# A change to a kernel

A Trainium2 kernel in raw Bass. Each change is traced through the code before it is run; then its result is given, and at the end why.

## The inputs

The reference program's inputs, by name, type and shape:

~~~text
x: float32 [3125, 128]
src: int32 [100000]
dst: int32 [100000]
edge_type_8: int32 [100000]
edge_weight1: float32 [100000, 1]
L0_gnn_W1l: float32 [128, 128]
L0_gnn_b1: float32 [128]
L0_gnn_W1r: float32 [128, 128]
L0_gnn_W2l: float32 [128, 128]
L0_gnn_b2: float32 [128]
L0_gnn_W2r: float32 [128, 128]
L1_gnn_q_w0: float32 [128, 128]
L1_gnn_q_b0: float32 [128]
L1_gnn_k_w0: float32 [128, 128]
L1_gnn_k_b0: float32 [128]
L1_gnn_v_w0: float32 [128, 128]
L1_gnn_v_b0: float32 [128]
L1_gnn_s_w0: float32 [128, 128]
L1_gnn_s_b0: float32 [128]
L1_gnn_q_w1: float32 [128, 128]
L1_gnn_q_b1: float32 [128]
L1_gnn_k_w1: float32 [128, 128]
L1_gnn_k_b1: float32 [128]
L1_gnn_v_w1: float32 [128, 128]
L1_gnn_v_b1: float32 [128]
L1_gnn_s_w1: float32 [128, 128]
L1_gnn_s_b1: float32 [128]
L2_gnn_Wq: float32 [128, 128]
L2_gnn_bq: float32 [128]
L2_gnn_Wk: float32 [128, 128]
L2_gnn_bk: float32 [128]
L2_gnn_Wv: float32 [128, 128]
L2_gnn_bv: float32 [128]
L2_gnn_Wo: float32 [128, 128]
L2_gnn_bo: float32 [128]
L2_gnn_edge_bias: float32 [8, 8]
L2_gnn_W1: float32 [128, 128]
L2_gnn_b1: float32 [128]
L2_gnn_W2: float32 [128, 128]
L2_gnn_b2: float32 [128]
L2_gnn_g1: float32 [128]
L2_gnn_be1: float32 [128]
L2_gnn_g2: float32 [128]
L2_gnn_be2: float32 [128]
L3_gnn_W1: float32 [128, 128]
L3_gnn_b1: float32 [128]
L3_gnn_W2: float32 [128, 128]
L3_gnn_b2: float32 [128]
~~~

## The kernel

This version passes the check below. Parts that the changes do not touch are left out, as marked.

~~~python
from contextlib import ExitStack
import concourse.bass as bass
from concourse import mybir
F32 = mybir.dt.float32
BF16 = mybir.dt.bfloat16
F8 = mybir.dt.float8e4
I32 = mybir.dt.int32
U8 = mybir.dt.uint8
ALU = mybir.AluOpType
ACT = mybir.ActivationFunctionType
AX = mybir.AxisListType
P = 128
N = 3125
E = 100000
D = 128
HEADS = 8
CH = D // HEADS
TYPES = 8
NB = 25
NX = N // NB
NP = P
NODES = NP * NB
EVEN = 112
GROUP = 14
GROUPS = 56
RING = 3
OUT = 2
LOOPS = GROUPS // RING
# ... lines 29 to 34 stand in the diff
CHUNKS = 784
SPANS = GROUPS // SHARE
MOVES = SHARE + 1
STEPS = GROUP * GROUPS
# ... lines 39 to 41 left out
LO = 64
HI = NODES // LO
AW = D + 2 * HEADS
# ... lines 45 to 50 stand in the diff
NEG = -1.0e30
SCALE = CH ** -0.5
EPS = 1e-5
SUM, ATT, MAX = "sum", "att", "max"
KINDS = [SUM, SUM, ATT, ATT, ATT, MAX, MAX]
PASSES = len(KINDS)
# ... lines 57 to 68 left out
def in_stages(phase, after=0):
# ... lines 70 to 74 left out
def out_last(phase, after=0):
# ... lines 76 to 80 left out
def ordered(phase, order, after=0):
# ... lines 82 to 85 left out
def job_plan():
    plan, at, done, by_vector, taken = {}, 0, [], [], {False: 0, True: 0}
# ... lines 88 to 100 left out
def gnn_kernel(nc, A):
    JOB, TAKEN, BY_VECTOR = job_plan()
    MARK = {}
    NORM = {}
    def job_end(name, b):
        first, n = JOB[name, b]
        return TAKEN[first + n - 1]
    ctx = ExitStack()
    with ctx:
        def sb(name, shape, dt=F32):
            return ctx.enter_context(nc.sbuf_tensor(name, shape, dt))
        def sem(name):
            return ctx.enter_context(nc.semaphore(name))
        def dram(name, shape, dt=F32):
            return nc.dram_tensor(name, shape, dt, kind="Internal").ap()
# ... lines 116 to 119 left out
        rows[MAX] = rows[SUM]
        dst_unsorted = dram("dst_unsorted", [EPAD], I32)
# ... lines 122 to 134 stand in the diff
        H = sb("H", [P, NB, D])
        KEEP = sb("KEEP", [P, NB * D])
        src_i = sb("src_i", [P, STEPS], I32)
        dst_i = sb("dst_i", [P, STEPS], I32)
        flags = sb("flags", [P, GROUPS, GROUP + 1])
        bias = sb("bias", [P, STEPS, HEADS])
        W = sb("W", [P, 20, D])
        brow3 = sb("brow3", [3, LINEAR, D], BF16)
        affine = sb("affine", [P, 4, D])
        ebias = sb("ebias", [P, TYPES, HEADS])
        ident = sb("ident", [P, P])
        upper = sb("upper", [HI, HI])
        ones_bf = sb("ones_bf", [3, P], BF16)
        lo_iota = sb("lo_iota", [P, LO])
        lo_iota_i = sb("lo_iota_i", [P, LO], I32)
        part_i = sb("part_i", [P, 1], I32)
        head_i = sb("head_i", [P, 1], I32)
# ... lines 152 to 164 stand in the diff
        chunk_i = sb("chunk_i", [P, SPANS], I32)
        chunk_bit = sb("chunk_bit", [P, 2, SPANS], I32)
# ... lines 167 to 172 left out
        before = sb("before", [P, 1], I32)
# ... lines 174 to 178 left out
        tails = sb("tails", [P, 3, D])
# ... lines 180 to 193 left out
        rinv = sb("rinv", [P, NB])
        rden = sb("rden", [P, NB, HEADS])
# ... lines 196 to 201 stand in the diff
        last_rows = arena[0:NP, 0:NB * AW]
        kvq = arena[0:NP, NB * AW:NB * AW + QBUF * PER_BANK * 3 * D].rearrange(
# ... lines 204 to 217 left out
        other = arena[:, 8 * STEPS:9 * STEPS]
        edges_back = arena[:, 0:4 * STEPS].bitcast(I32).rearrange("p (t c) -> p t c", c=4)
# ... lines 220 to 225 stand in the diff
        GD, GS = GROUP * D, (GROUP + 1) * D
        far_q = {k: (KEEP[:, 0:GD] if k == 4 else H[:, 0:GROUP, :].rearrange("p j f -> p (j f)"))
# ... lines 228 to 232 left out
        typef = work[:, NB * P:NB * P + STEPS]
        type_i = work[:, 6 * STEPS:7 * STEPS].bitcast(I32)
# ... lines 235 to 240 stand in the diff
            return a.rearrange("p (f t) -> p f t", t=GROUP + 1)[:, :, t]
        banks_ps = ctx.enter_context(nc.psum_tensor("banks_ps", [P, 4 * 512], F32))
        bank = [banks_ps[:, b * 512:(b + 1) * 512] for b in range(4)]
# ... lines 244 to 254 stand in the diff
        s_edges = sem("edges_loaded")
        s_weights = sem("weights_loaded")
        s_parts = sem("bias_parts_laid")
        s_const = sem("constants_made")
# ... lines 259 to 261 left out
        s_vec = sem("vec_done")
        s_pe = sem("pe_jobs")
        s_act = sem("act_jobs")
# ... lines 265 to 268 left out
        s_norm = sem("norm_scaled")
        s_table = sem("tables_stored")
# ... lines 271 to 287 left out
        s_store = [sem(f"rows_stored{o}") for o in range(OUT)]
        s_agg = sem("agg_groups")
        s_spread = sem("rows_spread")
        s_att = sem("att_steps")
        s_weigh = sem("weights_exped")
        s_rows = sem("att_rows_laid")
        s_hot = sem("hots_made")
        s_hist = sem("hist_groups")
        s_bias = sem("bias_steps")
        s_off = sem("offsets_summed")
# ... lines 298 to 303 stand in the diff
        s_head = sem("heads_landed")
        s_hexp = sem("head_exps")
        s_patch = sem("heads_stored")
        s_node = [sem(f"node_rows_landed{b}") for b in range(NBLK)]
# ... lines 308 to 315 stand in the diff
            return att_number(k) * (MOVES * SPANS) + g // SHARE * MOVES + 2 + g % SHARE
        def stored(k, g):
            return 16 * (k * (GROUPS // OUT) + g // OUT)
        def scanned(k, g):
            return sum(KINDS[j] != ATT for j in range(k)) * GROUPS + g + 1
        def per_att(k, each):
            return sum(each(j) for j in range(k) if KINDS[j] == ATT) * GROUPS
        A_STEPS = {k: 6 + (k == 4) for k in range(PASSES)}
        B_STEPS = 3
# ... lines 325 to 328 left out
        def after_a(k, g, i):
            first = A_STEPS[k] * g + B_STEPS * (g - 1)
            if isinstance(g, int) and g == 0:
                first = 0
# ... lines 333 to 355 left out
        def table_count(k):
            return 16 * NBLK * sum(KINDS[j] != ATT for j in range(k + 1))
        def kvq_stores(b):
            return 2
        def kvq_count(k, b):
            mine = range(b % QBUF, NBLK, QBUF)
            return 16 * (att_number(k) * sum(kvq_stores(i) for i in mine) + sum(kvq_stores(i) for i in mine if i <= b))
# ... lines 363 to 369 stand in the diff
            done = [0]
            def step(ins, mark=None):
                done[0] += 1
                ins.then_inc(s_vec, 1)
                v.wait_ge(s_vec, done[0])
                if mark:
                    MARK[mark] = done[0]
# ... lines 377 to 385 left out
            def moments(name, src, b):
                b0, b1 = BLOCKS[b]
                for i in range(b0, b1):
                    ins = v.bn_stats(bn_st[0:NP, i, :], src[0:NP, i, :])
                step(ins)
                for i in range(b0, b1):
                    ins = v.bn_aggr(mean_var[0:NP, i, :], bn_st[0:NP, i, :])
# ... lines 393 to 396 left out
            def rectified(src, dst, b):
                for i in range(*BLOCKS[b]):
                    ins = v.tensor_scalar(dst[0:NP, i, :], src[0:NP, i, :], mean_var[0:NP, i, 0:1], 0.0,
# ... lines 400 to 405 left out
            def mapped(name, src, dst, b, row, more, mark=None):
                for i in range(*BLOCKS[b]):
                    ins = v.scalar_tensor_tensor(src[0:NP, i, :], src[0:NP, i, :], mean_var[0:NP, i, 0:1],
# ... lines 409 to 411 left out
                for i in range(*BLOCKS[b]):
                    ins = v.scalar_tensor_tensor(dst[0:NP, i, :], src[0:NP, i, :], rinv[0:NP, i:i + 1], more(i),
                                                 ALU.mult, ALU.add)
                step(ins, mark)
            RANK_FIRST, RANK_EACH = 5, 2 + 3 * (STEPS // SEVERAL)
            def rank_edges():
# ... lines 418 to 439 left out
                first = RANK_FIRST + P * RANK_EACH
# ... lines 441 to 467 left out
            for stage, b in in_stages("start"):
                if stage == 0:
# ... lines 470 to 472 left out
                    moments("h0", XR, b)
# ... lines 474 to 480 stand in the diff
            step(v.tensor_copy(small[:, 0:1], before[:, :]))
# ... lines 482 to 486 left out
            step(v.tensor_scalar(unsorted_i[:, :], flag_ps[:, 301:302], 0.0, None, ALU.is_gt), "order")
            unsorted = v.value_load(unsorted_i[0:1, 0:1], min_val=0, max_val=1)
# ... lines 489 to 495 stand in the diff
            step(v.tensor_tensor(equal[:, 1:STEPS], dstf[:, 1:STEPS], dstf[:, 0:STEPS - 1], ALU.is_equal))
# ... lines 497 to 532 left out
            step(v.tensor_copy(iota_ps, lo_iota[:, :]))
            def plain_group(k, g):
# ... lines 535 to 551 stand in the diff
                                iota_ps[:, 0:width].unsqueeze(1).to_broadcast([P, GROUP, width]),
                                ALU.is_equal).then_inc(s_hot, 1)
            def edge_bias(g, part):
                first = g * GROUP
                g3 = g * 3
                ready(s_bias, g3 + part)
# ... lines 558 to 569 stand in the diff
            def part_a(k, g):
                s, b, first = g % RING, g % 2, g * GROUP
                n = 0
                def chain(ins):
                    nonlocal n
                    n += 1
                    ins.then_inc(s_att, 1)
# ... lines 577 to 597 left out
            def move_on(k, g):
                rows3, span = window[:, g // SHARE % 2, :, :], g // SHARE
                at = window_moved(k, g)
# ... lines 601 to 684 left out
            def finish_setup():
                v.wait_ge(s_far, 1)
                step(v.tensor_scalar(slow_i[:, :], flag_ps[:, 300:301], 0.0, None, ALU.is_gt))
                step(v.tensor_scalar(small[:, 6:7], flag_ps[:, 300:301], 0.0, None, ALU.is_equal))
                step(v.tensor_scalar(late[:, :], work[:, 5 * STEPS:6 * STEPS], 0.0, small[:, 6:7], ALU.is_gt, ALU.mult),
                     "windows")
                step(v.tensor_copy(typef, type_i[:, :]))
                v.wait_ge(s_flagT, 1)
                step(v.tensor_copy(whole[:, :], flag_ps[:, 0:P]))
# ... lines 694 to 705 stand in the diff
                    step(v.tensor_scalar(brow[:, bi[name], :], brow[:, bi[name], :], SCALE, None, ALU.mult))
                parts = brow3[0:1, :, :], brow_low[:, 0, :, :], brow_low[:, 1, :, :]
                rest = brow[:, 0:LINEAR, :]
                for i, part in enumerate(parts):
                    step(v.tensor_copy(part, rest), "biases")
                    if i < 2:
                        step(v.tensor_tensor(brow_rest, rest, part, ALU.subtract))
# ... lines 713 to 725 stand in the diff
                    part_a(k, 0)
                    for g in range(GROUPS):
# ... lines 728 to 736 left out
            def fence_flags():
                step(v.tensor_scalar(flags[:, :, :], flags[:, :, :], -1.0, -NEG, ALU.add, ALU.mult), "fences")
# ... lines 739 to 744 stand in the diff
                step(v.tensor_tensor_scan(end_sb[:, :], hist_tmp[:, :], deg_sb[:, :], 0.0, ALU.mult, ALU.add),
                     "row_totals")
# ... lines 747 to 779 left out
            def projected(k, name, b, n_w):
# ... lines 781 to 786 left out
                for i in range(b0, b1):
                    j = JOB[name, b][0] + i - b0
                    ps = bank[j % 4][0:NP, :]
# ... lines 790 to 911 left out
        def _(act):
# ... lines 913 to 1023 left out
            def run_pass(k):
# ... lines 1025 to 1028 left out
                        near_pass(k)
                    return
# ... lines 1031 to 1047 stand in the diff
                act.wait_ge(s_vec, MARK[f"head_in{k}"])
                act.activation(head_w[:, 1:3, :], head_w[:, 1:3, :], ACT.Exp).then_inc(s_hexp, 1)
# ... lines 1050 to 1056 left out
            act.wait_ge(s_vec, MARK["flags"])
# ... lines 1058 to 1127 left out
        def _(pe):
# ... lines 1129 to 1132 left out
            def turn(name, b, src):
                b0, b1 = BLOCKS[b]
                ps = open_bank(JOB[name, b][0])
                for i in range(b0, b1):
                    ins = pe.transpose(ps[:, (i - b0) * NP:(i - b0 + 1) * NP], src[0:NP, i, 0:D], ident[0:NP, 0:NP])
                ins.then_inc(s_pe, 1)
            def linear(name, b, xt, w_at, xt_name, b_at=None):
                b0, b1 = BLOCKS[b]
                ps = open_bank(JOB[name, b][0])[0:NP, 0:(b1 - b0) * D]
# ... lines 1142 to 1145 left out
                for i in range(b0, b1):
                    ins = pe.matmul(ps[:, (i - b0) * D:(i - b0 + 1) * D], xt[:, i * NP:(i + 1) * NP], W[:, w_at, :],
                                    start=b_at is None, stop=b_at is None or i == b1 - 1)
                ins.then_inc(s_pe, 1)
            def project(name, b, w_at, n_w, xt_name):
                b0, b1 = BLOCKS[b]
                pe.wait_ge(s_act, job_end(xt_name, b))
                for i in range(b0, b1):
                    ps = open_bank(JOB[name, b][0] + i - b0)
                    pe.matmul(ps[0:NP, 0:n_w * D], aT[:, i * NP:(i + 1) * NP], W[:, w_at:w_at + n_w, :],
                              start=True, stop=True).then_inc(s_pe, 1)
            def carry_turns(k):
                n = 3 if KINDS[k] == ATT else 1
                if KINDS[k] == ATT:
                    pe.wait_ge(s_vec, MARK[f"tails{k}"])
# ... lines 1161 to 1173 stand in the diff
                    ins = pe.matmul(hist_ps[0:PAIR * HI, 0:PAIR * LO],
                                    hot_hi[:, g % 2, j:j + PAIR, :].rearrange("p j n -> p (j n)"),
                                    hot_lo[:, g % 2, j:j + PAIR, :].rearrange("p j n -> p (j n)"),
                                    start=False, stop=False, skip_group_check=True)
                ins.then_inc(s_hist, 1)
            def join_pairs():
                pe.wait_ge(s_vec, MARK["pairs"])
                for i in range(PAIR):
# ... lines 1182 to 1188 stand in the diff
                    turn("T_h0", b, H)
            pe.wait_ge(s_vec, MARK["disorder"])
            pe.matmul(flag_ps[:, 301:302], carT[:, 1, :], small[:, 9:10], start=True, stop=True).then_inc(s_order, 1)
            pe.wait_ge(s_vec, MARK["whole"])
            pe.matmul(flag_ps[:, P:2 * P], tails[:, 1, :], ident[:, :], start=True, stop=True)
            pe.matmul(flag_ps[:, 0:P], tails[:, 0, :], ident[:, :], start=True, stop=True).then_inc(s_flagT, 1)
            pe.wait_ge(s_vec, MARK["far"])
# ... lines 1196 to 1203 stand in the diff
            pe.wait_ge(s_vec, MARK["row_totals"])
            pe.matmul(flag_ps[0:HI, 256:257], upper[:, :], end_sb[:, LO - 1:LO], start=True, stop=True)\
                .then_inc(s_off, 1)
            carry_turns(0)
            pe.wait_ge(s_vec, MARK["biases"])
# ... lines 1209 to 1211 left out
            for stage, b in in_stages("sage1"):
                if stage == 0:
                    pe.wait_ge(s_vec, MARK[f"agg0_{b}"])
                    turn("T_agg0", b, node_rows(0))
                elif stage == 1:
                    linear("lin0", b, aT, wi["L0_gnn_W1l"], "T_agg0")
# ... lines 1218 to 1223 stand in the diff
            for stage, b in in_stages("sage2"):
                if stage == 0:
                    pe.wait_ge(s_vec, MARK[f"agg1_{b}"])
# ... lines 1227 to 1229 left out
                elif stage == 4:
                    pe.wait_ge(s_norm, NORM["in2", b])
# ... lines 1232 to 1249 left out
            for stage, b in in_stages("graph"):
                if stage == 0:
                    pe.wait_ge(s_vec, MARK[f"att4_{b}"])
# ... lines 1253 to 1255 left out
                elif stage == 4:
                    pe.wait_ge(s_vec, MARK[f"ffn4_{b}"])
                    turn("T_ffn4", b, T2)
                elif stage == 5:
                    b0, b1 = BLOCKS[b]
                    ps = open_bank(JOB["up4", b][0])
                    pe.wait_ge(s_act, job_end("T_ffn4", b))
                    pe.matmul(ps[:, 0:(b1 - b0) * NP], W[:, wi["L2_gnn_W1"], :], KEEP[:, b0 * NP:b1 * NP],
# ... lines 1264 to 1269 stand in the diff
                    pe.wait_ge(s_vec, MARK[f"z5_{b}"])
# ... lines 1271 to 1276 stand in the diff
                    pe.wait_ge(s_vec, MARK[f"z6_{b}"])
# ... lines 1278 to 1281 left out
        def _(sp):
# ... lines 1283 to 1286 left out
            sp.dma_start(XR[NX:NP, :, :], by_part(A["x"])[0:NP - NX, :, :]).then_inc(s_spare, 16)
# ... lines 1288 to 1301 left out
            for b, (b0, b1) in enumerate(BLOCKS):
                sp.wait_ge(s_norm, NORM["h0", b])
                sp.dma_start(block_of(table[0], b), H[0:NP, b0:b1, :]).then_inc(s_table, 16)
            for i, n in enumerate(W_ORDER):
                sp.dma_start(W[:, i, :], A[n]).then_inc(s_weights, 16)
            for i, n in enumerate(B_ORDER):
                sp.dma_start(brow[:, i, :], A[n].unsqueeze(0)).then_inc(s_weights, 16)
            for i, n in enumerate(AFFINE):
                sp.dma_start(affine[:, i, :], A[n].partition_broadcast(P)).then_inc(s_weights, 16)
# ... lines 1311 to 1313 left out
            sp.dma_start(colb[:, :], A["L2_gnn_b1"].unsqueeze(1), allow_slow_non_contiguous=True)\
                .then_inc(s_weights, 16)
# ... lines 1316 to 1321 stand in the diff
                    else:
# ... lines 1323 to 1328 stand in the diff
                    .then_inc(s_brow, 16)
            def store_kvq(k, name):
                for b, (b0, b1) in enumerate(BLOCKS):
# ... lines 1332 to 1334 left out
                    sp.wait_ge(s_evict, job_end(name, b))
                    sp.dma_start(block_of(table[k], b), rows3[:, :, 0:2 * D]).then_inc(done, 16)
                    sp.dma_start(block_of(qtable[k], b), queries).then_inc(done, 16)
                for b in range(NBLK - QBUF, NBLK):
                    sp.wait_ge(s_kvq[b % QBUF], kvq_count(k, b))
                pairs = bass.AP(qtable[k].tensor, 0, [[CHUNK * D, CHUNKS], [1, QROWS * D]])
                sp.dma_start(qchunks[k], pairs).then_inc(s_chunks, 16)
# ... lines 1342 to 1370 left out
            for b, (b0, b1) in enumerate(BLOCKS):
                sp.wait_ge(s_norm, NORM["h5", b])
                sp.dma_start(block_of(table[5], b), H[0:NP, b0:b1, :]).then_inc(s_table, 16)
# ... lines 1374 to 1376 left out
            for b, (b0, b1) in enumerate(BLOCKS):
                sp.wait_ge(s_vec, MARK[f"result_{b}"])
                for p0, p1 in ((0, EVEN), (EVEN, NX)):
                    sp.dma_start(block_of(A["out"], b)[p0:p1, :, :], XR[p0:p1, b0:b1, :]).then_inc(s_out, 16)
            sp.wait_ge(s_out, 32 * NBLK)
# ... lines 1382 to 1387 stand in the diff
            pool.memset(ident[:, :], 0.0).then_inc(s_zero, 1)
            pool.memset(upper[:, :], 1.0).then_inc(s_zero, 1)
            pool.wait_ge(s_zero, 2)
            pool.affine_select(out=ident[:, :], in_=ident[:, :], compare_op=ALU.not_equal, fill=1.0, base=0,
                               pattern=[[-1, P]], channel_multiplier=1).then_inc(s_const, 1)
            pool.affine_select(out=upper[:, :], in_=upper[:, :], compare_op=ALU.is_gt, fill=0.0, base=0,
                               pattern=[[1, HI]], channel_multiplier=-1).then_inc(s_const, 1)
# ... lines 1395 to 1410 left out
            def run_pass(k):
# ... lines 1412 to 1414 left out
                else:
                    pool.wait_ge(s_table, table_count(k))
                if KINDS[k] != ATT:
# ... lines 1418 to 1424 stand in the diff
                with pool.If(slow > 0):
# ... lines 1426 to 1432 left out
                with pool.Else():
                    for g in range(GROUPS):
                        s, first = g % RING, g * GROUP
# ... lines 1436 to 1460 left out
            def place_edges():
                first, each = 5, 2 + 3 * (STEPS // SEVERAL)
# ... lines 1463 to 1465 left out
                with pool.Fori(1, P) as j:
                    pool.wait_ge(s_rank, j * each + first)
# ... lines 1468 to 1475 left out
                by_place = sorted_edges.rearrange("(p t) c -> p t c", t=STEPS)
# ... lines 1477 to 1483 stand in the diff
                place_edges()
            run_pass(0)
            fetch_nodes(0)
            pool.wait_ge(s_vec, MARK["windows"])
# ... lines 1488 to 1509 left out
~~~

## The check

Each version is built for the chip and then run in the instruction-level simulator with its race detector on. The run must end, and the outputs must be finite and agree with the reference within bounds. A version can fail by a data race, a semaphore race, a deadlock, NaN or inf, wrong values, a read of memory that it has not written, or a refusal by the build. The simulator fills memory that was never written with NaN and refuses most reads of bytes that still belong to an earlier tile.

## Change 1, to the kernel above

~~~diff
--- before.py
+++ after.py
@@ -29,6 +29,11 @@
 SPAN = GROUP
 SEVERAL = 28
 PAIR = 2
+PIECES = 5
+PICKS = {0: 2, 1: 3, 5: 3, 6: 3}
+PICK_FROM = 2
+KEPT = 3
+MADE = {0: [0, 1], 1: [2]}
 SHARE = 4
 CHUNK = 4
 QROWS = 2 * CHUNK
@@ -45,6 +50,7 @@
 PER_BANK = 4
 BLOCKS = [(b, min(b + PER_BANK, NB)) for b in range(0, NB, PER_BANK)]
 NBLK = len(BLOCKS)
+PIECE = NB // PIECES
 QBUF = 3
 LINEAR = 6
 BIASES = 17
@@ -122,13 +128,15 @@
         sorted_edges = dram("sorted_edges", [EPAD, 4], I32)
         node_info = dram("node_info", [2, HI * LO])
         bias_rows = dram("bias_rows", [BIASES * D])
+        kept_hots = dram("kept_hots", [(GROUPS - PICK_FROM) * KEPT, P, NB * P], F8)
         WINDOW_AT = RING * GROUP * 2 * D
         arena = sb("arena", [P, WINDOW_AT + 2 * QROWS * D])
         ring = arena[:, 0:RING * GROUP * 2 * D].rearrange("p (s j w) -> p s j w", s=RING, j=GROUP)
         window = arena[:, WINDOW_AT:WINDOW_AT + 2 * QROWS * D].rearrange("p (s r f) -> p s r f", s=2, r=QROWS)
         ring_plain = arena[:, 0:RING * GROUP * D].rearrange("p (s j w) -> p s j w", s=RING, j=GROUP)
         outs = sb("outs", [P, OUT * GROUP * AW])
-        out_plain = outs[:, 0:OUT * GROUP * D].rearrange("p (s j w) -> p s j w", s=OUT, j=GROUP)
+        out_plain = outs[:, 0:GROUP * D].rearrange("p (j w) -> p j w", j=GROUP)
+        sums_plain = outs[:, GROUP * D:(2 * GROUP + 1) * D]
         out_att = outs[:, :].rearrange("p (s j w) -> p s j w", s=OUT, j=GROUP)
         work = sb("work", [P, 8192])
         XR = sb("XR", [P, NB, D])
@@ -152,13 +160,20 @@
         zero_bf = sb("zero_bf", [P, PAIR * LO], BF16)
         bias_row = sb("bias_row", [P, 4 * D])
         near_idx = sb("near_idx", [P, RING, 2, GROUP], I32)
-        LO_AT = RING * GROUP * D
-        HI_AT = LO_AT + GROUP * LO
-        hot_lo = arena[:, LO_AT:HI_AT].bitcast(BF16).rearrange("p (b j n) -> p b j n", b=2, j=GROUP)
-        hot_hi = arena[:, HI_AT:HI_AT + GROUP * HI].bitcast(BF16).rearrange("p (b j n) -> p b j n", b=2, j=GROUP)
-        DECAY_AT, SUMS_AT = HI_AT + GROUP * HI, HI_AT + GROUP * HI + (GROUP + 1) * D
-        decay_plain = arena[:, DECAY_AT:SUMS_AT]
-        sums_plain = arena[:, SUMS_AT:SUMS_AT + (GROUP + 1) * D]
+        DECAY_AT = RING * GROUP * D
+        decay_plain = arena[:, DECAY_AT:DECAY_AT + (GROUP + 1) * D]
+        SOURCE_AT = DECAY_AT + (GROUP + 1) * D
+        pick_src = arena[:, SOURCE_AT:SOURCE_AT + 2 * P].rearrange("p (u n) -> p u n", u=2)
+        pick_tile = arena[:, SOURCE_AT + 2 * P:SOURCE_AT + 4 * P].bitcast(BF16).rearrange(
+            "p (b u e) -> p b u e", b=2, u=2)
+        TABLE_AT = WINDOW_AT + 2 * QROWS * D - 3 * NB * D // 2
+        parts3 = arena[:, TABLE_AT:TABLE_AT + 3 * NB * D // 2].bitcast(BF16).rearrange(
+            "p (a i f) -> p a i f", a=3, f=D)
+        h_flat = H[:, :, :].rearrange("p i f -> p (i f)")
+        tile_no = h_flat[:, 0:NB * P // 2].bitcast(BF16).rearrange("p (i e) -> p i e", e=P)
+        hot_small = h_flat[:, NB * P // 2:NB * P].bitcast(F8).rearrange("p (u n) -> p u n", u=2)
+        tile_base = sb("tile_base", [P, 1])
+        first_i = sb("first_i", [P, 1], I32)
         late = sb("late", [P, STEPS], U8)
         next_on = sb("next_on", [P, GROUPS], U8)
         chunk_on = sb("chunk_on", [P, 2, SPANS], U8)
@@ -196,6 +211,8 @@
         UA = sb("UA", [P, 2, 2, HEADS, GROUP + 1])
         MLS = sb("MLS", [P, RING, 2, HEADS, GROUP + 1])
         MS, LS = MLS[:, :, 0, :, :], MLS[:, :, 1, :, :]
+        hot_hi = MLS[:, :, :, :, :].rearrange("p s a h t -> p (s a h t)")[:, 0:GROUP * HI].bitcast(BF16).rearrange(
+            "p (b j n) -> p b j n", b=2, j=GROUP)
         fences = sb("fences", [P, 2, HEADS, GROUP + 1])
         DE = sb("DE", [P, 2, 2, HEADS, GROUP])
         LD = sb("LD", [P, 2, HEADS, GROUP + 1])
@@ -220,6 +237,8 @@
         MORE_AT = NB * P + STEPS + GROUP * TYPES * (1 + HEADS)
         bias_flat = bias[:, :, :].rearrange("p t h -> p (t h)")
         brow = bias_flat[0:1, NB * P:NB * P + 17 * D].rearrange("p (i f) -> p i f", f=D)
+        ROWS_AT = NB * P + 17 * D
+        hot_lo = bias_flat[:, ROWS_AT:ROWS_AT + GROUP * LO].bitcast(BF16).rearrange("p (b j n) -> p b j n", b=2, j=GROUP)
         LOW_AT = NB * P + STEPS
         brow_low = work[0:1, LOW_AT:LOW_AT + LINEAR * D].bitcast(BF16).rearrange("p (a i f) -> p a i f", a=2, f=D)
         brow_rest = work[0:1, LOW_AT + LINEAR * D:LOW_AT + 2 * LINEAR * D].rearrange("p (i f) -> p i f", f=D)
@@ -235,6 +254,17 @@
         hot_ty = work[:, NB * P + STEPS:NB * P + STEPS + GROUP * TYPES].rearrange("p (j k) -> p j k", k=TYPES)
         bias_k = work[:, NB * P + STEPS + GROUP * TYPES:MORE_AT].rearrange(
             "p (j h k) -> p j h k", k=TYPES, h=HEADS)
+        left = {k: (bias_flat if k == 0 else work)[:, 0:NB * D].rearrange("p (i f) -> p i f", f=D) for k in PICKS}
+        HOT = NB * P // 2
+        made_at = {(0, 0, 0): (bias_flat, 0), (0, 1, 0): (bias_flat, HOT),
+                   (0, 0, 1): (work, 2 * STEPS), (0, 1, 1): (work, LOW_AT + 17 * D),
+                   (1, 2, 0): (work, MORE_AT), (1, 2, 1): (work, MORE_AT + HOT)}
+        hot_made = {key: a[:, at:at + HOT].bitcast(BF16).rearrange("p (i e) -> p i e", e=P)
+                    for key, (a, at) in made_at.items()}
+        KEPT_AT = NB * P // 4
+        def kept_flat(k, b):
+            n = len(kept(k))
+            return work[:, b * n * KEPT_AT:(b + 1) * n * KEPT_AT].bitcast(F8).rearrange("p (u n) -> p u n", u=n)
         def by_edge(a):
             return a.rearrange("p (f t) -> p t f", t=GROUP + 1)[:, 1:GROUP + 1, :]
         def column(a, t):
@@ -244,11 +274,12 @@
         pair_ps = ctx.enter_context(nc.psum_tensor("pair_ps", [P, 4 * 512], F32))
         hist_ps, flag_ps = pair_ps[:, 0:512], pair_ps[:, 512:1024]
         iota_ps = flag_ps[:, 384:384 + LO]
-        ebias_ps = flag_ps[:, 448:448 + HEADS * TYPES].rearrange("p (h k) -> p h k", k=TYPES)
         cin_ps, cout_ps = pair_ps[:, 1024:1536], pair_ps[:, 1536:2048]
         msg = banks_ps[:, 0:GS]
         prod = pair_ps[:, 0:GD].rearrange("p (j f) -> p j f", j=GROUP)
         next_q = pair_ps[:, GD:GS]
+        pick_bank = [ps[:, 0:3 * D].rearrange("p (a f) -> p a f", a=3) for ps in (cin_ps, cout_ps, hist_ps)]
+        source_ps = {k: flag_ps[:, 0:len(units) * P].rearrange("p (u e) -> p u e", e=P) for k, units in MADE.items()}
         LA = banks_ps[:, GS:GS + HEADS * (GROUP + 1)].rearrange("p (h t) -> p h t", h=HEADS)
         s_x = [sem(f"x_loaded{b}") for b in range(NBLK)]
         s_spare = sem("spare_rows_filled")
@@ -298,6 +329,15 @@
         s_info = sem("node_info_stored")
         s_infold = sem("node_info_loaded")
         s_kvq = [sem(f"kvq_stored{i}") for i in range(QBUF)]
+        s_col = sem("pick_sources_laid")
+        s_across = sem("pick_sources_turned")
+        s_tile = sem("pick_tiles_numbered")
+        s_onehot = sem("pick_onehots_made")
+        s_small = sem("pick_onehots_narrowed")
+        s_kept = sem("pick_onehots_stored")
+        s_back8 = [sem(f"pick_onehots_loaded{b}") for b in range(2)]
+        s_pick = sem("rows_picked")
+        s_whole = sem("picked_rows_whole")
         s_cin = sem("carry_turned")
         s_cexp = sem("carry_exps")
         s_cout = sem("carry_turned_back")
@@ -308,8 +348,30 @@
         s_out = sem("output_stored")
         def uses(s, g=GROUPS):
             return len(range(s, g, RING))
+        def picks(k, g):
+            return PICKS[k] if k in PICKS and g >= PICK_FROM else 0
+        def made(k):
+            return MADE.get(k, [])
+        def kept(k):
+            return {1: [0, 1], 5: [0, 1, 2], 6: [0, 1, 2]}.get(k, [])
+        def step_of(u):
+            return GROUP - 1 - u
+        def pick_number(k, g, u):
+            return (GROUPS - PICK_FROM) * sum(PICKS[j] for j in PICKS if j < k) + (g - PICK_FROM) * PICKS[k] + u
+        def made_group(k, g):
+            return (GROUPS - PICK_FROM) * sum(bool(made(j)) for j in range(k)) + g - PICK_FROM
+        def made_number(k, g, i):
+            return (GROUPS - PICK_FROM) * sum(len(made(j)) for j in range(k)) + (g - PICK_FROM) * len(made(k)) + i
+        def loads(k, g):
+            return 16 * ((GROUPS - PICK_FROM) // 2 * sum(bool(kept(j)) for j in range(k)) + (g - PICK_FROM) // 2 + 1)
+        land_count = {}
+        so_far = [0] * RING
+        for pass_k in range(PASSES):
+            for group in range(GROUPS):
+                so_far[group % RING] += 16 * (GROUP - picks(pass_k, group))
+                land_count[pass_k, group] = so_far[group % RING]
         def landed(k, g):
-            return 16 * GROUP * (k * uses(g % RING) + uses(g % RING, g) + 1)
+            return land_count[k, g]
         def window_landed(k, span):
             return 16 * (att_number(k) * (SPANS // 2) + span // 2 + 1)
         def window_moved(k, g):
@@ -363,7 +425,7 @@
         def node_count(k, b):
             return 16 * (BLOCKS[b][1] - BLOCKS[b][0]) * (k + 1)
         def slot_out(k, g):
-            return (out_att if KINDS[k] == ATT else out_plain)[:, g % OUT, :, :]
+            return out_att[:, g % OUT, :, :] if KINDS[k] == ATT else out_plain
         block = ctx.enter_context(nc.Block())
         @block.vector
         def _(v):
@@ -474,7 +536,7 @@
                     rectified(XR, H, b)
                 elif stage == 1:
                     inverse_root("h0", b)
-            v.wait_ge(s_const, 4)
+            v.wait_ge(s_const, 5)
             v.wait_ge(s_edges, 16 * 9)
             v.wait_ge(s_before, 32)
             step(v.tensor_copy(dstf, dst_i[:, :]))
@@ -489,7 +551,7 @@
             with v.If(unsorted > 0):
                 rank_edges()
             step(v.tensor_copy(dstf, dst_i[:, :]), "ordered")
-            step(v.memset(out_plain[:, OUT - 1, GROUP - 1, :], 0.0))
+            step(v.tensor_copy(tile_base[:, :], first_i[:, :]))
             step(v.memset(window, 0.0))
             step(v.memset(zero_bf[:, :], 0.0))
             step(v.memset(equal[:, 0:1], 0.0))
@@ -535,17 +597,54 @@
                 ops = (ALU.mult, ALU.add) if KINDS[k] == SUM else (ALU.add, ALU.max)
                 v.wait_ge(s_spread, scanned(k, g))
                 v.tensor_tensor_scan(sums_plain, decay_plain, msg, 0.0, *ops).then_inc(s_agg, 1)
+                if PICK_FROM <= g + 1 < GROUPS:
+                    whole_rows(k, g + 1)
                 if k == 0:
                     hots(g, 0)
                     hots(g, 1)
                 if k == 1:
                     for part in range(3):
                         edge_bias(g, part)
+                if made(k) and g + 3 < GROUPS:
+                    one_hots(k, g + 3)
+            def whole_rows(k, g):
+                for u in range(PICKS[k]):
+                    v.wait_ge(s_pick, pick_number(k, g, u) + 1)
+                    v.tensor_reduce(ring_plain[:, g % RING, step_of(u), :], pick_bank[u].rearrange("p a f -> p f a"),
+                                    AX.X, ALU.add).then_inc(s_whole, 1)
+            def one_hots(k, g):
+                v.wait_ge(s_tile, made_group(k, g) + 1)
+                if g - 2 >= PICK_FROM:
+                    v.wait_ge(s_small, made_number(k, g - 2, len(made(k)) - 1) + 1)
+                for i, u in enumerate(made(k)):
+                    for piece in range(PIECES):
+                        t0, t1 = piece * PIECE, (piece + 1) * PIECE
+                        ins = v.tensor_tensor(hot_made[k, u, g % 2][:, t0:t1, :],
+                                              pick_tile[:, g % 2, len(made(k)) - 1 - i, :].unsqueeze(1).to_broadcast([P, PIECE, P]),
+                                              tile_no[:, t0:t1, :], ALU.is_equal)
+                    ins.then_inc(s_onehot, 1)
+            def take_apart(k):
+                if k in (0, 5):
+                    v.wait_ge(s_norm, NBLK if k == 0 else 4 * NBLK)
+                else:
+                    v.wait_ge(s_act, job_end("lin0" if k == 1 else "lin5", NBLK - 1))
+                rest = left[k]
+                step(v.tensor_copy(parts3[:, 0, :, :], H[:, :, :]))
+                step(v.tensor_tensor(rest, H[:, :, :], parts3[:, 0, :, :], ALU.subtract))
+                step(v.tensor_copy(parts3[:, 1, :, :], rest))
+                step(v.tensor_tensor(rest, rest, parts3[:, 1, :, :], ALU.subtract))
+                step(v.tensor_copy(parts3[:, 2, :, :], rest), f"parts{k}")
+                if made(k):
+                    v.wait_ge(s_table, table_count(k))
+                    v.wait_ge(s_act, job_end(f"T_h{k}", NBLK - 1))
+                    step(v.tensor_copy(tile_no, lo_iota[:, 1:NB + 1].unsqueeze(2).to_broadcast([P, NB, P])))
+                    one_hots(k, PICK_FROM)
             def hots(g, part):
                 b = g % 2
                 first = g * GROUP
                 if part == 0:
                     ready(s_hist, g)
+                    v.wait_ge(s_tile, made_group(0, min(g + 3, GROUPS - 1)) + 1)
                 hot, width = ((hot_lo, LO), (hot_hi, HI))[part]
                 v.tensor_tensor(hot[:, b, :, :],
                                 lohi[:, part, first:first + GROUP].unsqueeze(2).to_broadcast([P, GROUP, width]),
@@ -558,12 +657,12 @@
                 if part == 0:
                     v.tensor_tensor(hot_ty[:, :, :],
                                     typef[:, first:first + GROUP].unsqueeze(2).to_broadcast([P, GROUP, TYPES]),
-                                    iota_ps[:, 0:TYPES].unsqueeze(1).to_broadcast([P, GROUP, TYPES]),
+                                    lo_iota[:, 0:TYPES].unsqueeze(1).to_broadcast([P, GROUP, TYPES]),
                                     ALU.is_equal).then_inc(s_bias, 1)
                 elif part == 1:
                     v.tensor_tensor(bias_k,
                                     hot_ty.unsqueeze(2).to_broadcast([P, GROUP, HEADS, TYPES]),
-                                    ebias_ps.unsqueeze(1).to_broadcast([P, GROUP, HEADS, TYPES]),
+                                    ebias[:, :, :].rearrange("p k h -> p h k").unsqueeze(1).to_broadcast([P, GROUP, HEADS, TYPES]),
                                     ALU.mult).then_inc(s_bias, 1)
                 else:
                     v.tensor_reduce(bias[:, first:first + GROUP, :], bias_k, AX.X, ALU.add).then_inc(s_bias, 1)
@@ -694,12 +793,10 @@
                 step(v.tensor_copy(contT[:, :], flag_ps[:, P:2 * P]))
                 step(v.tensor_scalar(contF[:, :], contT[:, :], -1.0, -NEG, ALU.add, ALU.mult))
                 step(v.tensor_scalar(fenceT[:, :], whole[:, :], -1.0, -NEG, ALU.add, ALU.mult))
-                step(v.memset(MLS[:, :, :, :, :], 0.0))
                 step(v.memset(LD[:, :, :, :], 0.0))
                 step(v.memset(ones_bf[:, :], 1.0))
             def prepare_weights():
                 v.wait_ge(s_weights, 16 * N_WEIGHTS)
-                step(v.tensor_copy(ebias_ps, ebias[:, :, :].rearrange("p k h -> p h k")))
                 for name in ("L1_gnn_q_w0", "L1_gnn_q_w1", "L2_gnn_Wq"):
                     step(v.tensor_scalar(W[:, wi[name], :], W[:, wi[name], :], SCALE, None, ALU.mult))
                 for name in ("L1_gnn_q_b0", "L1_gnn_q_b1", "L2_gnn_bq"):
@@ -713,13 +810,16 @@
                         rest = brow_rest
             def run_pass(k):
                 if KINDS[k] != ATT:
+                    if k == 0:
+                        finish_setup()
+                    take_apart(k)
                     for g in range(GROUPS):
-                        if k == 0 and g == GROUPS // 2:
-                            finish_setup()
                         if k == 0 and g == GROUPS * 3 // 4:
                             prepare_weights()
                         plain_group(k, g)
                     v.wait_ge(s_agg, scanned(k, GROUPS - 1))
+                    if made(k):
+                        v.wait_ge(s_kept, 16 * (made_group(k, GROUPS - 1) + 1))
                 else:
                     v.wait_ge(s_begun, att_number(k) + 1)
                     move_on(k, 0)
@@ -739,6 +839,7 @@
             def degrees():
                 v.wait_ge(s_hist, GROUPS + 2)
                 step(v.tensor_copy(hist_pairs[:, :], hist_ps[0:PAIR * HI, 0:PAIR * LO]), "pairs")
+                step(v.memset(MLS[:, :, :, :, :], 0.0))
                 v.wait_ge(s_hist, GROUPS + 3)
                 step(v.tensor_copy(deg_sb[:, :], hist_ps[0:HI, 256:256 + LO]))
                 step(v.memset(hist_tmp[:, :], 1.0))
@@ -1031,17 +1132,54 @@
                 act.wait_ge(s_act, job_end({0: "T_h0", 1: "T_h1", 5: "up4", 6: "lin5"}[k], NBLK - 1))
                 if k == 5:
                     act.wait_ge(s_evict, job_end("down4", NBLK - 1))
+                if made(k):
+                    lay_sources(k, PICK_FROM)
+                    number_tiles(k, PICK_FROM)
+                    lay_sources(k, PICK_FROM + 1)
                 for g in range(GROUPS + 1):
                     if g:
-                        act.wait_ge(s_agg, scanned(k, g - 1))
-                        act.wait_ge(s_store[(g - 1) % OUT], stored(k, g - 1))
-                        act.copy(out_plain[:, (g - 1) % OUT, :, :], by_edge(sums_plain)).then_inc(s_rows, 1)
+                        lay_sums(k, g - 1)
                     if g < GROUPS:
                         act.copy(decay_plain.rearrange("p (f t) -> p f t", t=GROUP + 1),
                                  flags[:, g, :].unsqueeze(1).to_broadcast([P, D, GROUP + 1]))
                         act.wait_ge(s_land[g % RING], landed(k, g))
+                        if picks(k, g):
+                            act.wait_ge(s_whole, pick_number(k, g, PICKS[k] - 1) + 1)
                         act.copy(by_edge(msg), ring_plain[:, g % RING, :, :])
-                        act.copy(column(msg, 0), column(sums_plain, GROUP) if g else zero_bf[:, 0:D])                            .then_inc(s_spread, 1)
+                        act.copy(column(msg, 0), column(sums_plain, GROUP) if g else zero_bf[:, 0:D])\
+                            .then_inc(s_spread, 1)
+                        if made(k) and g + 3 < GROUPS:
+                            if k == 0 and g:
+                                act.wait_ge(s_hot, g * 2)
+                            number_tiles(k, g + 3)
+                        if made(k) and g + 4 < GROUPS:
+                            lay_sources(k, g + 4)
+                        if made(k) and PICK_FROM <= g + 2 < GROUPS:
+                            narrow(k, g + 2)
+            def lay_sums(k, g):
+                act.wait_ge(s_agg, scanned(k, g))
+                if g:
+                    act.wait_ge(s_store[(g - 1) % OUT], stored(k, g - 1) + 16)
+                elif k:
+                    for o in range(OUT):
+                        act.wait_ge(s_store[o], stored(k, 0))
+                act.copy(out_plain, by_edge(sums_plain)).then_inc(s_rows, 1)
+            def lay_sources(k, g):
+                first, n = g * GROUP + step_of(made(k)[-1]), len(made(k))
+                act.copy(pick_src[:, 0:n, :], src_i[:, first:first + n].unsqueeze(2).to_broadcast([P, n, P]))\
+                    .then_inc(s_col, 1)
+            def number_tiles(k, g):
+                n = len(made(k))
+                act.wait_ge(s_across, made_group(k, g) + 1)
+                act.activation(pick_tile[:, g % 2, 0:n, :], source_ps[k], ACT.Relu, bias=tile_base[:, 0:1])\
+                    .then_inc(s_tile, 1)
+            def narrow(k, g):
+                for i, u in enumerate(made(k)):
+                    act.wait_ge(s_onehot, made_number(k, g, i) + 1)
+                    if i == 0 and made_group(k, g):
+                        act.wait_ge(s_kept, 16 * made_group(k, g))
+                    act.copy(hot_small[:, i, :], hot_made[k, u, g % 2].rearrange("p i e -> p (i e)"), saturate=False)\
+                        .then_inc(s_small, 1)
             def carry_exps(k):
                 act.wait_ge(s_vec, MARK[f"carry_in{k}"])
                 act.activation(carE[:, :, :], carE[:, :, :], ACT.Exp).then_inc(s_cexp, 1)
@@ -1161,13 +1299,45 @@
                 else:
                     pe.wait_ge(s_rows, rows_base[k] + GROUPS)
                 for i in range(n):
-                    src = tails[:, i, :] if KINDS[k] == ATT else out_plain[:, OUT - 1, GROUP - 1, :]
+                    src = tails[:, i, :] if KINDS[k] == ATT else out_plain[:, GROUP - 1, :]
                     ins = pe.transpose(cin_ps[:, i * P:(i + 1) * P], src, ident[:, :])
                 ins.then_inc(s_cin, 1)
                 pe.wait_ge(s_vec, MARK[f"carry{k}"])
                 for i in range(n):
                     ins = pe.transpose(cout_ps[:, i * P:(i + 1) * P], tails[:, i, :], ident[:, :])
                 ins.then_inc(s_cout, 1)
+            def across(k, g):
+                pe.wait_ge(s_col, made_group(k, g) + 1)
+                for i in range(len(made(k))):
+                    ins = pe.matmul(source_ps[k][:, i, :], pick_src[:, i, :], ident[:, :], start=True, stop=True)
+                ins.then_inc(s_across, 1)
+            def pick(k, g):
+                for u in range(PICKS[k]):
+                    if u in kept(k):
+                        if u == 0:
+                            pe.wait_ge(s_back8[g % 2], loads(k, g))
+                        hot = kept_flat(k, g % 2)[:, u, :].rearrange("p (i e) -> p i e", e=P)
+                    else:
+                        pe.wait_ge(s_onehot, made_number(k, g, made(k).index(u)) + 1)
+                        hot = hot_made[k, u, g % 2]
+                    if g > PICK_FROM:
+                        pe.wait_ge(s_whole, pick_number(k, g - 1, u) + 1)
+                    for t in range(NB):
+                        ins = pe.matmul(pick_bank[u], hot[:, t, :], parts3[:, :, t, :],
+                                        start=t == 0, stop=t == NB - 1)
+                    ins.then_inc(s_pick, 1)
+            def pick_rows(k):
+                pe.wait_ge(s_vec, MARK[f"parts{k}"])
+                if made(k):
+                    across(k, PICK_FROM)
+                    across(k, PICK_FROM + 1)
+                for g in range(GROUPS):
+                    if PICK_FROM <= g + 2 < GROUPS:
+                        pick(k, g + 2)
+                    if k == 0:
+                        count_degrees(g)
+                    if made(k) and g + 4 < GROUPS:
+                        across(k, g + 4)
             def count_degrees(g):
                 pe.wait_ge(s_hot, (g + 1) * 2)
                 for j in range(0, GROUP, PAIR):
@@ -1182,7 +1352,7 @@
                     ins = pe.matmul(hist_ps[0:HI, 256:256 + LO], ident[0:PAIR * HI, i * HI:(i + 1) * HI],
                                     hist_pairs[:, i * LO:(i + 1) * LO], start=i == 0, stop=i == PAIR - 1)
                 ins.then_inc(s_hist, 1)
-            pe.wait_ge(s_const, 6)
+            pe.wait_ge(s_const, 7)
             for stage, b in in_stages("start"):
                 if stage == 2:
                     pe.wait_ge(s_norm, NORM["h0", b])
@@ -1196,8 +1366,7 @@
             pe.matmul(flag_ps[:, 300:301], carT[:, 1, :], small[:, 5:6], start=True, stop=True).then_inc(s_far, 1)
             pe.matmul(hist_ps[0:PAIR * HI, 0:PAIR * LO], zero_bf[:, 0:PAIR * HI], zero_bf[:, :], start=True, stop=False,
                       skip_group_check=True).then_inc(s_hist, 1)
-            for g in range(GROUPS):
-                count_degrees(g)
+            pick_rows(0)
             pe.matmul(hist_ps[0:PAIR * HI, 0:PAIR * LO], zero_bf[:, 0:PAIR * HI], zero_bf[:, :], start=False, stop=True,
                       skip_group_check=True).then_inc(s_hist, 1)
             join_pairs()
@@ -1218,6 +1387,7 @@
                 else:
                     pe.wait_ge(s_act, job_end("lin0", b))
                     turn("T_h1", b, H)
+            pick_rows(1)
             carry_turns(1)
             for _, b in in_stages("right1"):
                 linear("xw1", b, KEEP, wi["L0_gnn_W2r"], "T_h1", bi["L0_gnn_b2"])
@@ -1264,6 +1434,7 @@
                               start=True, stop=True).then_inc(s_pe, 1)
                 elif stage == 6:
                     linear("down4", b, aT, wi["L2_gnn_W2"], "up4", bi["L2_gnn_b2"])
+            pick_rows(5)
             carry_turns(5)
             for stage, b in in_stages("gin1"):
                 if stage == 0:
@@ -1271,6 +1442,7 @@
                     turn("T_z5", b, node_rows(5))
                 else:
                     linear("lin5", b, aT, wi["L3_gnn_W1"], "T_z5", bi["L3_gnn_b1"])
+            pick_rows(6)
             carry_turns(6)
             for stage, b in in_stages("gin2"):
                 if stage == 0:
@@ -1316,6 +1488,11 @@
             def store_rows(k):
                 w = AW if KINDS[k] == ATT else D
                 dst = rows[KINDS[k]].rearrange("(p t) f -> p (t f)", t=STEPS)
+                if kept(k):
+                    sp.wait_ge(s_kept, 16 * made_group(1 if k == 1 else 2, PICK_FROM))
+                    sp.wait_ge(s_vec, MARK[f"parts{k}"])
+                    load_kept(k, PICK_FROM)
+                    load_kept(k, PICK_FROM + 1)
                 for g in range(GROUPS):
                     if KINDS[k] == ATT:
                         sp.wait_ge(s_rows, rows_base[k] + 2 * (g + 1))
@@ -1323,6 +1500,21 @@
                         sp.wait_ge(s_rows, rows_base[k] + g + 1)
                     sp.dma_start(dst[:, g * (GROUP * w):(g + 1) * (GROUP * w)],
                                  slot_out(k, g).rearrange("p j f -> p (j f)")).then_inc(s_store[g % OUT], 16)
+                    if made(k) and PICK_FROM <= g + 2 < GROUPS:
+                        keep(k, g + 2)
+                    if kept(k) and PICK_FROM + 2 <= g + 3 < GROUPS:
+                        sp.wait_ge(s_pick, pick_number(k, g + 1, len(kept(k)) - 1) + 1)
+                        load_kept(k, g + 3)
+            def keep(k, g):
+                n, first = len(made(k)), (g - PICK_FROM) * KEPT + made(k)[0]
+                sp.wait_ge(s_small, made_number(k, g, n - 1) + 1)
+                sp.dma_start(kept_hots[first:first + n].rearrange("u p n -> p u n"), hot_small[:, 0:n, :])\
+                    .then_inc(s_kept, 16)
+            def load_kept(k, g):
+                first = (g - PICK_FROM) * KEPT
+                sp.dma_start(kept_flat(k, g % 2),
+                             kept_hots[first:first + len(kept(k))].rearrange("u p n -> p u n"))\
+                    .then_inc(s_back8[g % 2], 16)
             def spread_biases(k):
                 first, n = bi[FIRST_BIAS[k]], 3 + (k != 4)
                 sp.dma_start(bias_row[:, 0:n * D], bias_rows[first * D:(first + n) * D].partition_broadcast(P))\
@@ -1382,6 +1574,7 @@
         @block.gpsimd
         def _(pool):
             pool.iota(lo_iota_i[:, :], [[1, LO]], base=0, channel_multiplier=0).then_inc(s_const, 1)
+            pool.iota(first_i[:, :], [[0, 1]], base=1, channel_multiplier=-NB).then_inc(s_const, 1)
             pool.iota(part_i[:, :], [[0, 1]], base=-1, channel_multiplier=STEPS).then_inc(s_const, 1)
             pool.iota(column_no_i, [[1, STEPS]], base=0, channel_multiplier=0).then_inc(s_const, 1)
             pool.iota(part_less_i, [[1, P]], base=0, channel_multiplier=-1).then_inc(s_const, 1)
@@ -1418,7 +1611,7 @@
                     for g in range(GROUPS):
                         if g >= RING:
                             pool.wait_ge(s_spread, scanned(k, g - RING))
-                        for j in range(GROUP):
+                        for j in range(GROUP - picks(k, g)):
                             fetch(ring_plain[:, g % RING, j, :], table[k], src_i[:, g * GROUP + j:g * GROUP + j + 1],
                                   s_land[g % RING])
                     return
@@ -1477,7 +1670,7 @@
                 pool.dma_start(edges_back, by_place).then_inc(s_back, 16)
                 pool.dma_start(before[1:P, :], by_place[0:P - 1, STEPS - 1, 1:2], allow_slow_non_contiguous=True)\
                     .then_inc(s_back, 16)
-            pool.wait_ge(s_const, 6)
+            pool.wait_ge(s_const, 7)
             pool.wait_ge(s_vec, MARK["order"])
             unsorted = pool.value_load(unsorted_i[0:1, 0:1], min_val=0, max_val=1)
             with pool.If(unsorted > 0):
~~~

### Trace

1. Hunks in order.
- Constants: PIECES, PICKS, KEPT, MADE, PIECE=5.
- DRAM `kept_hots`; `out_plain` becomes one slot and `sums_plain` moves into `outs`.
- In `arena`: decay, `pick_src`, `pick_tile`, `parts3`. In `H`: `tile_no`, `hot_small`. New `tile_base`, `first_i`.
- `hot_hi` moves into MLS, `hot_lo` into `bias`. `left`, `hot_made`, `kept_flat` lie over `work` and `bias`.
- PSUM: `pick_bank` on cin, cout, hist; `source_ps` on the flag bank; `ebias_ps` goes.
- Ten semaphores and the counting helpers.
- Vector: `whole_rows`, `one_hots`, `take_apart`, a wait in `hots`, `finish_setup` moved to the front, the MLS memset moved.
- ACT: `lay_sums`, `lay_sources`, `number_tiles`, `narrow`. PE: `across`, `pick`, `pick_rows`. SP: `keep`, `load_kept`. Pool: one iota more, fewer fetches.

2. Space inside buffers. WINDOW_AT = 3*14*256 = 10752, and the arena ends at 12800. Decay 5376..7296, `pick_src` to 7552, `pick_tile` to 7808, `parts3` 8000..12800. `outs` holds 4032 and the new views end at 3712. MLS holds 3*2*8*15 = 720 and `hot_hi` needs 14*50 = 700. `hot_lo` is 5376..6272 and bias ends at 784*8 = 6272. In `H`, 1600 + 1600 = 3200. The highest `hot_made` ends at 8192, the size of `work`. All views fit; the new SBUF tensors add only two 4-byte columns.

3. Overlaps in time. Pass 0: `hot_made` in bias 0..3200 lies below `brow` (3200..5376). In work, 1568..3168 lies below `typef` (3200..3984), and 6160..7760 lies above `brow_rest`, which ends at 5520. Pass 1: kept buffers take 0..3200, `bias_k` ends at MORE_AT = 4992, and made buffers take 4992..8192. These are disjoint. `left[1]` covers 0..3200, and SP loads only after `MARK["parts1"]`, which follows the last use of `left`. Where `lohi` and `aT` lie is left out.

4. Does `parts3` break the zeroed window? It overwrites 10752..12800 after the memset. Read as fp32, each word has a bf16 value in its high half, so finite inputs give finite words. `move_on`'s handling is left out; nothing printed shows a need for zeros there.

5. Values. `first_i` is 1-25p. `across` computes `pick_src.T @ ident`, so every row m holds src[e]. Relu(src+1-25p) is i+1 exactly on the owning partition, at most 0 clamped below it, and 26 or more above it; bf16 keeps 0..25 distinct from all larger values. `tile_no` is 1..25. Unit order: `made(0)[-1]`=1 gives columns 12 and 13, and `len-1-i` takes index 1 (column 13) for u=0, matching `step_of(0)`=13. Pass 1 uses column 11 for u=2. Correct. Three bf16 parts restore the fp32 row to about 24 bits.

6. Constants: lo, first, part, column, part_less are 5 iotas, and two selects make 7. Waits of 5 and 7 agree. `tile_base` is written by vector before `parts0`; ACT reaches it through `s_across`, and PE waited on `parts0`.

7. Flag bank in pass 0: can `hots` read `iota_ps` while PE or ACT uses `source_ps`? The Trainium skill's PSUM page makes accesses by two engines to one bank and quadrant at the same time an error even at disjoint columns. `hots(0)` waits `s_tile` 2, so `number_tiles(3)` is done. `across(4)` follows `count_degrees(0)`, which waits `s_hot` 2. `hots(1)` waits `s_tile` 3 = `number_tiles(4)`, which itself waited `across(4)`. Before `number_tiles(4)` ACT also waits `s_hot` 2. A middle trip g=20 repeats this with 23 and 24. At g=53..55 the min clamps at group 55. `across(3)` against the `number_tiles(2)` read: `s_col` 2 comes from `lay_sources(3)`, after `number_tiles(2)` in ACT's FIFO. Ordered. Pass 1 reads `lo_iota` and `ebias` from SBUF instead.

8. Pick banks. Pass 0 takes cin and cout only, leaving hist to the degree counts. `pick(g,u)` waits `s_whole` of (g-1,u). Pass 1 takes hist too, after `parts1`, hence after `degrees` has read it if that runs between passes; its call is left out. `carry_turns` waits for all rows, so the last reduction is done.

9. One-hot buffers. `one_hots(4)` reuses buffer 0 of group 2. In vector group 1 `whole_rows(2)` has waited `s_pick(2)`, so PE is done, and `s_small` for group 2 covers the ACT read. `pick_tile[0]` is rewritten by `number_tiles(4)` after `lay_sums(0)` waited scan 0, which is after `one_hots(2)`. `pick_src` is rewritten only after `s_across` of the previous group.

10. Deadlock, pass 0. PE trip g: `pick(g+2)` needs `one_hots(g+2)` (vector g-1) and whole(g+1) (vector g, after scan g). `count_degrees(g)` needs `hots(g)`, which needs tile g+3, which needs `across(g+3)` from PE trip g-1. ACT `narrow(g+2)` needs kept g+1, stored by SP after `s_rows` of g-1, which ACT's own `lay_sums(g-1)` gave earlier. No cycle. Last: `narrow(55)` is at g=53, `keep(55)` at SP trip 53, and vector's final wait is 16*54.

11. Kept loads. Each pass loads each parity 27 times: `loads(1,2)`=16, `loads(5,2)`=16*28. Load g+3 waits the pick of g+1 in the same buffer; g=1 gives load 4 after pick 2. Initial `s_kept` waits are 16*54 and 16*108. DRAM slots 0,1 come from pass 0 and 2 from pass 1. A DMA reading DRAM that another wrote needs the full semaphore, which is met.

12. Single `out_plain`. `lay_sums(g)` waits `stored(k,g-1)+16` on the right parity: g=1 waits 16 on store 0, and g=2 waits 16 on store 1. Pass 5's scan writes `outs` where pass 4's stores read; `take_apart(5)` waits for h5, computed from rows already stored and fetched. ACT's spread(g) follows `lay_sums(g-1)`, and the scan waits spread, so `sums_plain` is safe.

13. Ring. Groups 0 and 1 fetch 14 rows, later ones 12 or 11; `land_count` sums 16*(14-picks) per slot and stays 224 for attention. `whole_rows(g+1)` writes columns the pool leaves alone, after ACT read group g-2.

14. H reuse. `tile_no` is written after `s_table` and T_h are done. Pass end waits `s_kept`, so `hot_small` is free before lin0 writes H. MLS is zeroed after `s_hist` GROUPS+2, when PE's reads of `hot_hi` are over. `finish_setup` at the front waits `s_far` and `s_flagT`, both issued by PE before `pick_rows(0)`, and `across` waits `parts0`.

15. Legality. Kept weights are fp8 against bf16 moving data; the Trainium skill does not forbid the mix. The reduction has one PSUM input and an SBUF output. Whether `4 * NBLK` on `s_norm` is h5's count rests on left-out lines; four norm stages are plausible.

16. No printed line leads to a failure. The riskiest new access is the shared flag bank, closed by `v.wait_ge(s_tile, made_group(0, min(g + 3, GROUPS - 1)) + 1)` together with `act.wait_ge(s_hot, g * 2)`. Residual doubt lies in the hidden overlays of `work` and `arena` and in the builder's view of mixed dtypes. The forecast is a pass.

Verdict before the run: it passes the check (chance of passing: 73 in 100).

### Result

The version passed the check. It also gave the right result on a Trainium2 chip.

## Why change 1 passed

A near version failed with a data race:

~~~text
PsumBankConflict: PSUM bank conflict (core 0): Activation READ(pair_ps) and the earlier DVE READ(pair_ps) both use PSUM bank 5, partitions 0-31, and nothing orders them: the earlier instruction is DVE instruction #166 and engine Activation is only synchronized with DVE instructions through #163.
Prior Instruction I-507 : DVE TensorTensor out=[dt.bfloat16@MLS_set:[[1440, 128], [1, 700]]] in=[dt.float32@work_set+784:[[8192, 128], [1, 14], [0, 50]], dt.float32@pair_ps_set+896:[[2048, 128], [0, 14], [1, 50]]] op=AluOpType.is_equal  update:S[hots_made]++1
[cut]
~~~

From that version to this one:

~~~diff
--- before.py
+++ after.py
@@ -645,5 +645,5 @@
                 if part == 0:
                     ready(s_hist, g)
-                    v.wait_ge(s_across, made_group(0, min(g + 3, GROUPS - 1)) + 1)
+                    v.wait_ge(s_tile, made_group(0, min(g + 3, GROUPS - 1)) + 1)
                 hot, width = ((hot_lo, LO), (hot_hi, HI))[part]
                 v.tensor_tensor(hot[:, b, :, :],
@@ -1149,10 +1149,12 @@
                         act.copy(column(msg, 0), column(sums_plain, GROUP) if g else zero_bf[:, 0:D])\
                             .then_inc(s_spread, 1)
-                        if made(k) and PICK_FROM <= g + 2 < GROUPS:
-                            narrow(k, g + 2)
                         if made(k) and g + 3 < GROUPS:
+                            if k == 0 and g:
+                                act.wait_ge(s_hot, g * 2)
                             number_tiles(k, g + 3)
                         if made(k) and g + 4 < GROUPS:
                             lay_sources(k, g + 4)
+                        if made(k) and PICK_FROM <= g + 2 < GROUPS:
+                            narrow(k, g + 2)
             def lay_sums(k, g):
                 act.wait_ge(s_agg, scanned(k, g))
~~~

The easiest place to break was the flag bank in pass 0. `hots` reads `iota_ps` there on the Vector engine, while ACT reads `source_ps` there in `number_tiles`. The PSUM page counts two engines in one bank and quadrant as a collision even when both only read, and the message applies that rule to bank 5.

In the near version `hots(0, 0)` waited only for `s_across` 2. That proves the matmul of group 3 is done, but not ACT's read of it. The named instruction is `hots(0, 1)`: its `pair_ps` offset 896 is 512 + 384, and `work` offset 784 with 50 columns is the high part of group 0. Its partner was likely `number_tiles(0, 3)`, since the message does not print the ACT instruction.

Now `v.wait_ge(s_tile, made_group(0, min(g + 3, GROUPS - 1)) + 1)` waits for that read's own increment, so `number_tiles(g + 3)` precedes `hots(g)`. In the other direction, `act.wait_ge(s_hot, g * 2)` holds `number_tiles(g + 3)` until `hots(g - 1)` is done. PE already implied this: `across(g + 3)` follows `count_degrees(g - 1)`. Moving `narrow` behind them takes its waits out of the path to `s_tile`; no run shows that the order alone decides anything.

The trace in hindsight. The forecast was right, and step 7 decided it: `s_tile` 2 before `hots(0)` and 3 before `hots(1)`, with `across(4)` behind `count_degrees(0)`. Step 5 has its two sides swapped if they are read as partition numbers: partitions numbered below the owning one hold 26 or more, and those numbered above it are clamped to 0. Neither matches `tile_no`, so the conclusion stands. Step 10's cycle check leaves out the added `s_hot` wait; that wait needs only `hots(g - 1)`, so it closes no cycle.

Step 3 left the place of `lohi` open, and the near message puts its high part at `work` offset 784. Step 8 rested on the unseen call of `degrees`, step 15 on a guess of four norm stages and on the mix of fp8 weights with bf16 moving data. The result shows the build took the mix and the values agreed; it is consistent with the other guesses without proving each. Where `aT` lies is still not printed.

To carry over. When two engines read different columns of one PSUM bank and quadrant, check that each waits, directly or through a third engine, for the other's earlier read to finish; when one reader waits on the matmul that fed the other, that does not show the other's read of it done.
